# A change to a kernel

A Trainium2 kernel in raw Bass for eight cores. Each change is traced through the code before it is run; then its result is given, and at the end why.

## The inputs

The reference program's inputs, by name, type and shape, before any split over the cores:

~~~text
L0_attn_x: float32 [8, 2048, 1024]
L0_attn_W_in: float32 [1024, 3072]
L0_attn_b_in: float32 [3072]
L0_attn_k0: float32 [1, 1024, 128]
L0_attn_k1: float32 [1, 1024, 128]
L0_attn_gamma: float32 [1024]
L0_attn_beta: float32 [1024]
L0_attn_W_out: float32 [1024, 1024]
L0_attn_b_out: float32 [1024]
L0_ffn_enc_W: float32 [1024, 2048]
L0_ffn_enc_b: float32 [2048]
L0_ffn_s2c_W: float32 [2048, 64]
L0_ffn_s2c_b: float32 [64]
L0_ffn_rW1: float32 [64, 64]
L0_ffn_rb1: float32 [64]
L0_ffn_rW2: float32 [64, 8]
L0_ffn_rb2: float32 [8]
L0_ffn_We1: float32 [8, 64, 1024]
L0_ffn_be1: float32 [8, 1024]
L0_ffn_We2: float32 [8, 1024, 64]
L0_ffn_be2: float32 [8, 64]
L0_ffn_c2s_W: float32 [64, 2048]
L0_ffn_c2s_b: float32 [2048]
L0_ffn_dec_W: float32 [2048, 1024]
L0_ffn_dec_b: float32 [1024]
L0_ffn_ln_g: float32 [1024]
L0_ffn_ln_b: float32 [1024]
~~~

## The kernel

This version passes the check below. Parts that the changes do not touch are left out, as marked.

~~~python
import math
import numpy as np
import concourse.bass as bass
import concourse.mybir as mybir
from concourse.bass_utils import run_bass_kernel_spmd
F32 = mybir.dt.float32
BF16 = mybir.dt.bfloat16
Alu = mybir.AluOpType
Act = mybir.ActivationFunctionType
AX = mybir.AxisListType.X
D = 1024
CH = 128
TQ = 512
NTQ = TQ // CH
class Ticks:
    def __init__(self, nc, known):
        self.nc, self.known = nc, known
        self.sems, self.count, self.value = {}, {}, {}
    def sem(self, name):
        if name not in self.sems:
            self.sems[name] = self.nc.alloc_semaphore(name)
        return self.sems[name]
    def _up(self, by, name, key):
        self.count[name] = self.count.get(name, 0) + by
        assert (name, key) not in self.value, (name, key)
        self.value[name, key] = self.count[name]
        return self.sem(name), by
    def up(self, name, *key):
        return self._up(1, name, key)
    def dma(self, name, *key):
        return self._up(16, name, key)
    def at(self, name, *key):
        if self.known is None:
            return self.sem(name), 1
        return self.sem(name), self.known[name, key]
    def all(self, name):
        return self.sem(name), 1 if self.known is None else self.known[name, "all"]
    def table(self):
        out = dict(self.value)
        for name, n in self.count.items():
            out[name, "all"] = n
        return out
def make_consts():
# ... lines 44 to 46 left out
    F = np.stack([np.cos(ang), np.sin(ang)])
    G = np.stack([np.cos(ang).T, np.sin(ang).T]) / 128.0
# ... lines 49 to 55 left out
SHAPES = [
# ... lines 57 to 70 left out
WEIGHTS = [n for n, _ in SHAPES]
BANK_OF = {1: 0, 6: 0, 7: 0, 4: 0, 2: 1, 5: 2, 3: 2}
OPENS = (1, 2, 5)
T_OF = {4: 3, 5: 0, 6: 1, 7: 2}
B_OF = {1: (0, 0), 2: (1, 0), 3: (1, 1)}
READ_BEFORE = {6: "a", 7: "b", 4: "c", 3: "C22"}
LATE = (2, 3, 0, 1)
NR = 7
K1 = 1024
EPS = 1e-5
def in_turn(n):
    out = [(0, 1)]
    for g in range(n):
        out += [(g, 2), (g, 6), (g, 5), (g, 7)]
        if g + 1 < n:
            out.append((g + 1, 1))
        out += [(g, 4), (g, 3)]
    return out
def side_by_side():
    return [(g, p) for p in (1, 2, 6, 5, 7, 4, 3) for g in range(2)]
def out_order():
    return [(g, p) for p in (1, 5, 2, 6, 7, 4, 3) for g in range(2)]
def enc_order():
    out = [(0, 1), (0, 2), (1, 1), (1, 2), (0, 6), (0, 5), (0, 7), (1, 6), (0, 4), (0, 3), (1, 5), (1, 7)]
    return out + [(2, 1), (1, 4), (1, 3)] + in_turn(4)[15:]
def plain_slots():
    return [(i, s, j, th) for i in range(3) for s in range(2) for j in range(2) for th in range(2)]
PROJ = ("v", "x1", "x2")
SPIKES, SPIKE_SLOT = [], []
# ... lines 100 to 103 left out
QUADS = {}
# ... lines 105 to 133 left out
def _build(T, known):
    NQ = T // TQ
    nc = bass.Bass("TRN2", target_bir_lowering=False)
    ticks = Ticks(nc, known)
    up, dma, at, every = ticks.up, ticks.dma, ticks.at, ticks.all
    dx = nc.dram_tensor("x", [T, D], F32, kind="ExternalInput").ap()
    dy = nc.dram_tensor("y", [T, D], F32, kind="ExternalOutput").ap()
    dw = {n: nc.dram_tensor(n, s, F32, kind="ExternalInput").ap() for n, s in SHAPES}
    dcF = nc.dram_tensor("cF", [2, 128, 128], F32, kind="ExternalInput").ap()
    dcG = nc.dram_tensor("cG", [2, 128, 128], F32, kind="ExternalInput").ap()
    dcI = nc.dram_tensor("cI", [128, 128], F32, kind="ExternalInput").ap()
    dcJ = nc.dram_tensor("cJ", [128, 128], F32, kind="ExternalInput").ap()
    tw = nc.dram_tensor("tw", [4 * len(QUADS), 128, K1], F32, kind="Internal").ap()
    zcar = nc.dram_tensor("zcar", [4, 128, 2, 512], F32, kind="Internal").ap()
    gdram = nc.dram_tensor("gdram", [2, 8, 512], F32, kind="Internal").ap()
    def sb(name, p, cols):
        return nc.alloc_sbuf_tensor(name, [p, cols], F32).ap()
# ... lines 151 to 165 left out
    s_half = sb("s_half", 128, 4)
# ... lines 167 to 173 left out
    s_gA = sb("s_gA", 128, 8)
    s_bA = sb("s_bA", 128, 8)
# ... lines 176 to 179 left out
    pb = [nc.alloc_psum_tensor("pb%d" % i, [128, 512], F32).ap() for i in range(8)]
    F_R, F_I, G_R, G_I, IDENT, JOIN = (s_cons[:, i * 128:(i + 1) * 128] for i in range(6))
    CHUNKS = chunk_order(NQ)
    SLOT = {key: n for n, key in enumerate(CHUNKS)}
    A_OF = {1: 0, 2: 1, 3: 6, 4: 3, 5: 4, 6: 5, 7: 2}
    A5_OF = {1: 0, 2: 1, 3: 1, 4: 3, 5: 4, 6: 0, 7: 2}
    OUT_OF = {1: 2, 2: 3, 3: 3, 4: 1, 5: 4, 6: 2, 7: 0}
    def operand(kind, pr):
        if kind in PROJ:
            return s_m[:, A_OF[pr] * 1024:][:, 0:1024]
        if kind == "enc":
            return s_r2[:, A_OF[pr] * 1024:][:, 0:1024]
        if kind == "out":
            return s_r2[:, OUT_OF[pr] * 1024:][:, 0:1024]
        return s_m[:, A5_OF[pr] * 2048:][:, 0:2048]
    def blk(buf, n, size=1024):
        return buf[:, n * size:(n + 1) * size]
    def v_of(h):
        return s_m[:, 7168:9216] if h == 0 else s_u[:, 2048:4096]
    def x1_of(h):
        return s_m[:, 9216:11264] if h == 0 else s_u[:, 0:2048]
    s_small = s_m[:, 10240:11264]
    def utile(t):
        return s_u[:, t * D:(t + 1) * D]
    def xs(n):
        return s_cv[:, n * 1024:(n + 1) * 1024]
    s_lng, s_lnb, s_decb = xs(2), xs(3), xs(4)
    def cvset(u, m):
        return s_cv[:, (u % 3) * 2048 + m * 512:][:, 0:512]
    def part(bank):
        return bank[:, :].rearrange("p (t c) -> p t c", c=256)
    def tmp(bset, n):
        return s_abc[:, bset * 1536 + n * 512:][:, 0:512]
    def dst(kind, g, th, s):
        if kind == "x2":
            return blk(s_r2, 2 * th + g)[:, s * 512:(s + 1) * 512].rearrange("p (t c) -> p t c", c=256)
        if kind in ("v", "x1"):
            buf = (v_of if kind == "v" else x1_of)(g).rearrange("p (t d) -> p t d", d=512)
            return buf[:, 2 * th:2 * th + 2, s * 256:(s + 1) * 256]
        buf = s_u.rearrange("p (t d) -> p t d", d=D)
        if kind == "out":
            th = 1 - th
        return buf[:, 2 * th:2 * th + 2, g * 512 + s * 256:][:, :, 0:256]
    def bias(kind, g, th, s):
        if kind == "x2":
            return s_b2[:, 4 * g + 2 * s:4 * g + 2 * s + 2].unsqueeze(2).broadcast_to([128, 2, 256])
        if kind in ("v", "x1"):
            col = (0 if kind == "v" else 512) + s * 256
            return s_bias[:, col:col + 256].unsqueeze(1).broadcast_to([128, 2, 256])
        if kind == "out":
            return dst(kind, g, th, s)
        return s_decb[:, g * 512 + s * 256:][:, 0:256].unsqueeze(1).broadcast_to([128, 2, 256])
    def weights(kind):
        if kind in PROJ:
            return dw["L0_attn_W_in"][:, PROJ.index(kind) * D:(PROJ.index(kind) + 1) * D], 1024
        if kind == "out":
            return dw["L0_attn_W_out"], 1024
        if kind == "enc":
            return dw["L0_ffn_enc_W"], 1024
        return dw["L0_ffn_dec_W"], 2048
    def quarter(kind, g, i, j, sub):
        w, k = weights(kind)
        r = i * (k // 2) + sub * 512
        c = g * 512 + j * 256
        return w[r:r + 512, c:c + 256].rearrange("(kc p) m -> p kc m", p=128)
    def as_chunk(ap):
        return ap.rearrange("p (kc m) -> p kc m", m=256)
    def stat(name, t):
        o = (("ln12", "ln3", "ln4", "ln5", "ln6").index(name) * 4 + t) * 24
        return lambda lo, hi: s_st[:, o + lo:o + hi]
    def ksp(cj, part_, h):
        return s_ksp[:, cj * 2048 + part_ * 1024 + h * 512:][:, 0:512]
# ... lines 252 to 255 left out
    MHALF, ZERO = s_half[:, 0:2], s_half[:, 2:3]
    def home(n):
        if n >= 6:
            return [utile(t) for t in range(NTQ)]
        return [blk(s_hb, i) for i in range(3)] + [s_g]
    def staging(m):
        return s_m[:, 4096 + m * 1024:][:, 0:1024] if m < 3 else blk(s_r2, 6)
    SUMMED = [("out", g, 0) for g in range(2)] + [("enc", g, 0) for g in range(4)]
    SUMMED += [("dec", g, j) for g in range(2) for j in range(2)]
    def blocks_in(eng, n):
        kind, g, sub = SUMMED[n]
        for m, (i, j) in enumerate(((0, 0), (0, 1), (1, 0), (1, 1))):
            eng.dma_start(as_chunk(home(n)[m]), quarter(kind, g, i, j, sub)).then_inc(*dma("tw_in", n, m))
    def sums_out(eng, n):
        b11, b12, b21, b22 = home(n)
        quad = QUADS[SUMMED[n]]
        eng.wait_ge(*at("qsum", n))
        for m, src in enumerate((b11, b22, b12, b21)):
            eng.dma_start(tw[4 * quad + m], src).then_inc(*dma("tw_out%d" % quad, m))
    def c2s_bank(f, n, e):
        return 3 * (n % 2) + e if f + 1 == NQ else 6 + e
    def after_slot(n):
        out = []
        for j in range(NTQ):
            for name, at_ in (("st5", 6 * j + 4), ("ap5", 6 * j + 5), ("st6", 6 * j + 7), ("ap6", 6 * j + 8),
                              ("out", 6 * j + 9)):
                if at_ == n:
                    out.append((name, LATE[j]))
            for name, at_ in (("st12", 6 * j + 1), ("ap12", 6 * j + 2), ("turn0", 6 * j + 3), ("turn1", 6 * j + 4)):
                if at_ == n:
                    out.append((name, j))
        return out
    def per_e(a):
        return a.unsqueeze(2).broadcast_to([128, 4, 8])
    def sync_program(sp):
        def load(key):
            n = SLOT[key]
            kind, s, g, pr, sub = key
            if n >= NR:
                old = CHUNKS[n - NR]
                if old[0] in ("we1", "we2"):
                    sp.wait_ge(*at(old[0], old[1], 8 * old[2] + 7))
                elif old[0] == "dec":
                    sp.wait_ge(*at("mm", *old[:4], old[4]))
                elif old[0] in PROJ and old[1] == 0:
                    sp.wait_ge(*at("mm", old[0], 0, old[2], old[3], 1))
                    sp.wait_ge(*at("tw", old[0], old[2]))
                else:
                    sp.wait_ge(*at("mm", *old[:4], 0))
            buf, sem = s_ring[n % NR], dma("ring%d" % (n % NR), *key)
            if kind == "we1":
                sp.dma_start(buf[:, :], dw["L0_ffn_We1"][2 * g:2 * g + 2].rearrange("e k h -> (e k) h")).then_inc(*sem)
            elif kind == "we2":
                sp.dma_start(buf.rearrange("p (e hc m) -> p e hc m", e=2, m=64),
                             dw["L0_ffn_We2"][2 * g:2 * g + 2].rearrange("e (hc p) m -> p e hc m", p=128)
                             ).then_inc(*sem)
            elif kind in PROJ and s == 0:
                sp.dma_start(as_chunk(buf), quarter(kind, g, pr[0], pr[1], 0)).then_inc(*sem)
            elif pr in B_OF:
                sp.dma_start(as_chunk(buf), quarter(kind, g, *B_OF[pr], sub)).then_inc(*sem)
            else:
                if s == (1 if kind in PROJ else 0):
                    sp.wait_ge(*every("tw_out%d" % QUADS[kind, g, sub]))
                sp.dma_start(buf[:, :], tw[4 * QUADS[kind, g, sub] + T_OF[pr]]).then_inc(*sem)
        def rows(q, t):
            return dx[q * TQ + t * 128:q * TQ + (t + 1) * 128, :]
        def carry_in(a, h, cj):
            sp.wait_ge(*at("spill%d%d" % (h, cj), a - 1))
            if cj == 0:
                if h == 0 and a >= 2:
                    sp.wait_ge(*at("ev", "dec", a - 2, 1, "C12"))
                if h == 1:
                    sp.wait_ge(*at("inv", a, 0, 5))
                    sp.wait_ge(*at("w", a, 0, 6))
                to = s_cv[:, 4096:6144].rearrange("p (m c) -> p m c", c=512)[:, 0:3:2, :]
            else:
                to = s_abc[:, 1536:2560].rearrange("p (m c) -> p m c", c=512)
            sp.dma_start(to, zcar[2 * h + cj]).then_inc(*dma("carry%d%d" % (h, cj), a))
        def bias_in(a, h):
            if a or h:
                sp.wait_ge(*(at("ev", "x1", a, 0, "C12" if a else "C22") if h else at("bout", a - 1, 3)))
            for i in range(2):
                col = i * D + h * 512
                sp.dma_start(s_bias[:, i * 512:(i + 1) * 512],
                             dw["L0_attn_b_in"][col:col + 512].unsqueeze(0).broadcast_to([128, 512])
                             ).then_inc(*dma("bias%d" % i, a, h))
        def gates_in(f, pair):
            if pair == 0:
                sp.wait_ge(*at("gdram", f))
            if pair >= 2:
                sp.wait_ge(*at("o_ev", f, pair - 2))
            elif f:
                sp.wait_ge(*at("o_ev", f - 1, pair + 2))
            else:
                sp.wait_ge(*every("tw_out%d" % QUADS["enc", 3, 0]))
            for e in range(2):
                row = gdram[f % 2, 2 * pair + e:2 * pair + e + 1, :].broadcast_to([64, 512])
                sp.dma_start(s_g[64 * e:64 * e + 64, (pair % 2) * 512:(pair % 2 + 1) * 512], row
                             ).then_inc(*dma("gates%d" % (pair % 2), f, pair, e))
        sp.dma_start(IDENT, dcI[:, :]).then_inc(*dma("ident"))
        for t in range(NTQ):
            sp.dma_start(utile(t), rows(0, t)).then_inc(*dma("x%d" % t, 0))
        for p in range(-1, NQ):
            f, a = p, p + 1
            if f >= 0:
                for i, (g, pr) in enumerate(enc_order()):
                    if a < NQ and i in (1, 3, 14, 20):
# ... lines 363 to 365 left out
                        else:
                            sp.wait_ge(*at("tp_xf", f, t, 7))
                        sp.dma_start(xs(t % 2), rows(a, t)).then_inc(*dma("x%d" % t, a))
                    if f == 0 and i in (6, 14, 21):
                        n = (6, 14, 21).index(i)
                        if n:
                            sp.wait_ge(*every("tw_out%d" % QUADS[SUMMED[5 + n]]))
                        else:
                            sp.wait_ge(*at("app", "ln4", 0, 3))
                            for t in range(NTQ):
                                sp.wait_ge(*at("x1out%d" % t, 0))
# ... lines 377 to 420 left out
            if f >= 0:
# ... lines 422 to 425 left out
                sp.dma_start(s_small[0:64, :], dw["L0_ffn_c2s_W"][:, 0:1024]
                             ).then_inc(*dma("c2sw", f, 0))
                sp.dma_start(s_small[64:128, :], dw["L0_ffn_c2s_W"][:, 1024:2048]
                             ).then_inc(*dma("c2sw", f, 1))
            if a < NQ:
                for i, (g, pr) in enumerate(out_order()):
                    if i == 3:
                        sp.wait_ge(*at("ev", "x1", a, 1, "C12" if a else "C22"))
                        sp.dma_start(s_bias[:, :], dw["L0_attn_b_out"].unsqueeze(0).broadcast_to([128, 1024])
                                     ).then_inc(*dma("bo", a))
                        sp.wait_ge(*at("fwd", a, 1, 3))
                        for t in range(2, 4):
# ... lines 438 to 476 left out
    def tensor_program(pe):
# ... lines 478 to 528 left out
        def turn_xn(a, t, half):
            src = utile(t) if a == 0 else xs(t % 2)
            bank = pb[6 + half] if a == 0 else pb[7]
            if half == 0:
                pe.wait_ge(*at("app", "xn", a, t))
            if a == 0 and t:
                pe.wait_ge(*at("xn_dv" if half else "xn_at", a, t - 1, 4 * half + 3))
            elif a and half:
                pe.wait_ge(*at("xn_at", a, t, 3))
            elif a and t:
                pe.wait_ge(*at("xn_at", a, t - 1, 7))
            for k in range(4):
                kc = 4 * half + k
                pe.transpose(bank[:, k * 128:(k + 1) * 128], src[:, kc * 128:(kc + 1) * 128], IDENT
                             ).then_inc(*up("tp_xn", a, t, kc))
        def turn_xf(a, t):
            for half in range(2):
                if half == 0:
                    pe.wait_ge(*at("app", "ln4", a, t))
                if t:
                    pe.wait_ge(*at("xf_at", a, t - 1, half))
                for k in range(4):
                    kc = 4 * half + k
                    pe.transpose(pb[6 + half][:, k * 128:(k + 1) * 128], xs(t)[:, kc * 128:(kc + 1) * 128], IDENT
                                 ).then_inc(*up("tp_xf", a, t, kc))
        def s2c(f, g, th, s):
            buf = blk(s_hb, SPIKES.index((g, th, s)) % 6, 512)
            pe.wait_ge(*at("sig", f, g, th, s))
            for c in range(2):
                n = g * 4 + 2 * s + c
                mm = pe.matmul(pb[6][64 * c:64 * c + 64, th * 256:(th + 1) * 256],
                               s_small[:, n * 64:(n + 1) * 64], buf[:, c * 256:(c + 1) * 256],
                               start=(g, th, s) == SPIKES[0], stop=(g, th, s) == SPIKES[-1],
                               tile_position=(0, 64 * c), skip_group_check=True)
            if (g, th, s) == SPIKES[-1]:
                mm.then_inc(*up("s2c", f))
            else:
                mm.then_inc(*up("s2c_part", f, g, th, s))
        def join(f):
            pe.wait_ge(*at("part", f))
            pe.matmul(pb[7][:, :], JOIN, s_tmp[:, :], start=True, stop=True).then_inc(*up("join", f))
        def hidden(f):
            pe.wait_ge(*at("cont", f))
            pe.matmul(pb[6][0:64, :], s_rw1[:, :], s_cont[0:64, :], start=True, stop=True).then_inc(*up("rw1", f))
        def logits(f):
            pe.wait_ge(*at("tanh", f))
            for t in range(NTQ):
                mm = pe.matmul(pb[7][:, t * 8:(t + 1) * 8], s_of[0:64, t * 128:(t + 1) * 128], s_rw2[:, :],
                               start=True, stop=True, skip_group_check=True)
            mm.then_inc(*up("rw2", f))
        def turn_gates(f):
            pe.wait_ge(*at("chosen", f))
            for t in range(NTQ):
                mm = pe.transpose(pb[6][0:8, t * 128:(t + 1) * 128], s_gt[:, t * 8:(t + 1) * 8], IDENT)
            mm.then_inc(*up("gates_tp", f))
        def forward(a, h, u):
# ... lines 585 to 598 left out
            pe.matmul(pb[4][:, :], F_R, src, start=True, stop=True)
            pe.matmul(pb[5][:, :], F_I, src, start=True, stop=True).then_inc(*up("fwd", a, h, u))
        def inverse(a, h, u):
            cj, i = u // 4, u % 4
# ... lines 603 to 609 left out
            if cj == 0:
                pe.matmul(pb[7][:, :], G_R, wr, start=True, stop=False)
                pe.matmul(pb[7][:, :], G_I, wi, start=False, stop=True).then_inc(*up("inv", a, h, u))
            else:
                for c in range(4):
# ... lines 615 to 619 left out
        def first_layer(f, n):
            pair, hc = n // 8, n % 8
            c = SLOT["we1", f, pair, 0, 0]
            if hc == 0:
                pe.wait_ge(*at("ring%d" % (c % NR), *CHUNKS[c]))
            if n >= 2:
                pe.wait_ge(*at("relu", f, n - 2))
            for e in range(2):
                mm = pe.matmul(pb[2 * (n % 2) + e][:, :], s_ring[c % NR][64 * e:64 * e + 64, hc * 128:(hc + 1) * 128],
                               s_cont[64 * e:64 * e + 64, :], start=True, stop=True, tile_position=(64 * e, 0))
            mm.then_inc(*up("we1", f, n))
        def second_layer(f, n):
            pair, hc = n // 8, n % 8
            c = SLOT["we2", f, pair, 0, 0]
            if hc == 0:
                pe.wait_ge(*at("ring%d" % (c % NR), *CHUNKS[c]))
                if pair:
                    pe.wait_ge(*at("o_ev", f, pair - 1))
            pe.wait_ge(*at("relu", f, n))
            for e in range(2):
# ... lines 640 to 643 left out
        def join_of(f):
            pe.wait_ge(*at("of", f, 3))
            pe.matmul(pb[6][:, :], JOIN, s_of[:, :], start=True, stop=True).then_inc(*up("join_of", f))
        def c2s(f, n):
            if n == 0:
# ... lines 649 to 660 left out
        def turn_taps(cj):
            if cj == 0:
                pe.wait_ge(*every("setup"))
            for c in range(8):
                mm = pe.transpose(pb[4 + 2 * cj + c // 4][:, (c % 4) * 128:(c % 4 + 1) * 128],
                                  s_cv[:, cj * 1024 + c * 128:cj * 1024 + (c + 1) * 128], IDENT)
                if c % 4 == 3:
                    mm.then_inc(*up("taps_tp", cj, c // 4))
        def spectra(cj, half):
            pe.wait_ge(*at("taps_ev", 1, 1))
            if cj or half:
                pe.wait_ge(*at("kev", cj - (half == 0), 1 - half, 1))
            rhs = s_cv[:, 2048 + cj * 1024 + half * 512:][:, 0:512]
            pe.matmul(pb[4][:, :], F_R, rhs, start=True, stop=True)
            pe.matmul(pb[5][:, :], F_I, rhs, start=True, stop=True).then_inc(*up("kfwd", cj, half))
        pe.wait_ge(*at("ident"))
        for t in range(2):
            turn_xn(0, t, 0)
            turn_xn(0, t, 1)
        for p in range(-1, NQ):
            f, a = p, p + 1
            if f >= 0:
                ready = 0
                for n, (g, pr) in enumerate(enc_order()):
# ... lines 685 to 692 left out
                            waits = (at("sig", f, g - 2, 1, 0), at("ev", *before, "C11"), at("ev", *before, "C12"))
                    elif g == 0 and pr in (6, 5, 7, 3):
                        waits = (at("xfS", f, {6: "S2", 5: "S1", 7: "S3", 3: "S4"}[pr]),)
                    product("enc", f, g, pr, g % 2, *waits)
                    if n == 0:
                        pe.wait_ge(*at("s2cw", f))
                        pe.wait_ge(*every("setup2"))
                    if f == 0 and n in (1, 2):
                        turn_xf(0, n + 1)
                    if n == 3:
                        pe.wait_ge(*at("xf_at", f, 3, 1))
                    if n >= 3:
                        while ready < len(SPIKES) and SPIKE_SLOT[ready] + 2 <= n:
                            s2c(f, *SPIKES[ready])
                            ready += 1
                    for what, t in after_slot(n):
                        if a < NQ and what in ("turn0", "turn1"):
                            turn_xn(a, t, int(what[4]))
                tail = SPIKES[ready:]
            for h in range(2):
                if a == 0:
                    for n, (i, s, j, th) in enumerate(plain_slots()):
                        if n < 4 and h == 0:
                            pe.wait_ge(*at("xn_dv" if j else "xn_at", 0, 2 * th + 1, 4 * j + 3))
                        if j == 0 and th == 0 and (h or n >= 8):
                            ib, sb_ = divmod((i * 2 + s - 2) % 6, 2)
                            pe.wait_ge(*at("ev", PROJ[ib], 0, h if n >= 8 else 0, ("C21", "C22")[sb_]))
                        plain(i, h, s, j, th)
# ... lines 721 to 848 left out
    def vector_program(dv):
        def evict(kind, s, g, step):
            bset = PROJ.index(kind) % 2 if kind in PROJ else g % 2
            sub = 1 if kind == "dec" else 0
            X, Y, Z = (part(pb[3 * bset + i]) for i in range(3))
# ... lines 854 to 868 left out
        def evict_enc(f, g, step):
            bset = g % 2
            kept = tmp(bset, {"C11": 0, "C12": 1, "C22": 2}[step])
            bank = pb[3 * bset + (1 if step == "C11" else 2)]
            dv.wait_ge(*at("aev", "enc", f, g, {"C11": "a", "C12": "b", "C22": "c"}[step]))
            dv.wait_ge(*at("mm", "enc", f, g, {"C11": 2, "C12": 3, "C22": 7}[step], 0))
            dv.tensor_tensor(kept, kept, bank[:, :], Alu.add).then_inc(*up("ev", "enc", f, g, step))
        def evict_plain(i, h, s, th):
            kind = PROJ[i]
            dv.wait_ge(*at("mm", kind, 0, h, (1, s), th))
            dv.tensor_tensor(dst(kind, h, th, s), part(pb[2 * s + th]), bias(kind, h, th, s), Alu.add
                             ).then_inc(*up("ev", kind, 0, h, ("C11", "C12", "C21", "C22")[2 * th + s]))
        def stats(name, s, t, src):
            st = stat(name, t)
            dv.bn_stats(st(0, 6), src[:, 0:512])
            dv.bn_stats(st(6, 12), src[:, 512:1024])
            dv.drain()
            dv.bn_aggr(st(12, 14), st(0, 12))
            dv.drain()
            if name == "ln12":
                dv.tensor_scalar(st(15, 16), st(13, 14), 1.0 + EPS, EPS * EPS, Alu.mult, Alu.add)
            dv.tensor_scalar(st(14, 15), st(13, 14), EPS, None, Alu.add)
            dv.tensor_scalar(st(20, 21), st(12, 13), -1.0, None, Alu.mult).then_inc(*up("st_" + name, s, t))
# ... lines 892 to 915 left out
        def taps_turned(cj, half):
            dv.wait_ge(*at("taps_tp", cj, half))
            dv.tensor_copy(s_cv[:, 2048 + cj * 1024 + half * 512:][:, 0:512], pb[4 + 2 * cj + half][:, :]
                           ).then_inc(*up("taps_ev", cj, half))
        def spectra(cj, half):
            dv.wait_ge(*at("kfwd", cj, half))
            for part_ in range(2):
                dv.tensor_copy(ksp(cj, part_, half), pb[4 + part_][:, :]).then_inc(*up("kev", cj, half, part_))
# ... lines 924 to 941 left out
        def gate(a, h, u):
            cj, i = u // 4, u % 4
            dv.wait_ge(*at("inv", a, h, u))
            dv.drain()
            if cj == 0:
                x1 = x1_of(h)[:, i * 512:(i + 1) * 512]
                dv.tensor_tensor(x1, pb[7][:, :], x1, Alu.mult).then_inc(*up("gate", a, h, u))
            else:
                x2 = blk(s_r2, 2 * (i // 2) + h).rearrange("p (c q) -> p c q", q=256)
                x2 = x2[:, :, (i % 2) * 128:(i % 2 + 1) * 128]
                dv.tensor_tensor(x2, pb[7].rearrange("p (c t) -> p c t", t=128), x2, Alu.mult
                                 ).then_inc(*up("gate", a, h, u))
        def weigh(f, pair):
            dv.wait_ge(*at("we2", f, 8 * pair + 7))
            dv.wait_ge(*at("gates%d" % (pair % 2), f, pair, 1))
            gates = s_g[:, (pair % 2) * 512:(pair % 2 + 1) * 512]
            to = s_of if pair == 0 else s_tmp
            dv.drain()
            dv.scalar_tensor_tensor(to[:, :], pb[6][:, :], s_be2[:, pair:pair + 1], gates, Alu.add, Alu.mult
                                    ).then_inc(*up("o_ev", f, pair))
            if pair:
                dv.drain()
                dv.tensor_tensor(s_of[:, :], s_of[:, :], s_tmp[:, :], Alu.add).then_inc(*up("of", f, pair))
        def route(f):
            dv.wait_ge(*at("rw2", f))
            dv.tensor_tensor(lg3, pb[7][:, 0:32].rearrange("p (t e) -> p t e", e=8),
                             s_rb2.unsqueeze(1).broadcast_to([128, 4, 8]), Alu.add)
            dv.drain()
            dv.tensor_reduce(M1, lg3, AX, Alu.max)
            dv.drain()
            dv.tensor_tensor(lg3, lg3, per_e(M1), Alu.subtract).then_inc(*up("shifted", f))
# ... lines 973 to 989 left out
        def sums(buf, size, name, key, which, blocks):
            for m in which:
                to, left, right, op = blocks[m]
                dv.drain()
                dv.tensor_tensor(blk(buf, to, size), blk(buf, left, size), blk(buf, right, size), op
                                 ).then_inc(*up(name, key, m))
        SEVEN = {"S1": (4, 2, 3, Alu.add), "S2": (5, 4, 0, Alu.subtract), "S3": (2, 0, 2, Alu.subtract),
                 "S4": (6, 1, 5, Alu.subtract)}
        FIVE = {"S1": (4, 0, 1, Alu.add), "S3": (0, 2, 0, Alu.subtract), "S2": (2, 4, 2, Alu.subtract),
                "S4": (3, 3, 2, Alu.subtract)}
        STEPS = {1: ("a",), 2: ("C11",), 6: ("b",), 5: (), 7: ("c", "C22"), 4: ("C21",), 3: ("C12",)}
        def residual(a, t):
            dv.wait_ge(*at("app", "ln3", a, t))
            dv.wait_ge(*at("xr%d" % t, a))
            dv.tensor_tensor(utile(t), utile(t), xs(t), Alu.add).then_inc(*up("res1", a, t))
            dv.drain()
            stats("ln4", a, t, utile(t))
# ... lines 1007 to 1019 left out
        def last_affine(t):
            f, st, u = NQ - 1, stat("ln5", t), utile(t)
            dv.wait_ge(*at("rs_ln5", f, t))
            dv.wait_ge(*at("lngb", f - 1, 1))
            dv.scalar_tensor_tensor(u, u, st(20, 21), s_lng, Alu.add, Alu.mult)
            dv.drain()
            dv.scalar_tensor_tensor(u, u, st(16, 17), s_lnb, Alu.mult, Alu.add)
            dv.drain()
            stats("ln6", f, t, u)
        def last_norm(t):
            f, st = NQ - 1, stat("ln6", t)
            dv.wait_ge(*at("rs_ln6", f, t))
            dv.tensor_scalar(utile(t), utile(t), st(20, 21), st(16, 17), Alu.add, Alu.mult
                             ).then_inc(*up("last", t))
        for t in range(NTQ):
            dv.wait_ge(*at("x%d" % t, 0))
            stats("ln12", 0, t, utile(t))
        dv.wait_ge(*at("gb", 1))
        for t in range(NTQ):
            to = blk(s_m, 2 * (t // 2) + 1)
            dv.wait_ge(*at("tp_xn", 0, t, 7))
            for kc in range(4, 8):
                dv.tensor_scalar(to[:, (kc - 4) * 256 + (t % 2) * 128:][:, 0:128],
                                 pb[7][:, (kc - 4) * 128:(kc - 3) * 128], s_gA[:, kc:kc + 1], s_bA[:, kc:kc + 1],
                                 Alu.mult, Alu.add).then_inc(*up("xn_dv", 0, t, kc))
        for p in range(-1, NQ):
            f, a = p, p + 1
            if f >= 0:
                for n, (g, pr) in enumerate(enc_order()):
                    for step in STEPS[pr]:
                        if step in ("C11", "C22", "C12"):
                            evict_enc(f, g, step)
                    for what, t in after_slot(n):
                        if f >= 1 and what == "st5":
                            dv.wait_ge(*at("sigd", f - 1, t))
                            stats("ln5", f - 1, t, utile(t))
                        if f >= 1 and what == "st6":
                            dv.wait_ge(*at("aff", f - 1, t))
                            stats("ln6", f - 1, t, utile(t))
                        if a < NQ and what == "st12":
                            dv.wait_ge(*at("x%d" % t, a))
                            stats("ln12", a, t, xs(t % 2))
                    if a < NQ and n == 24:
                        dv.wait_ge(*at("xn_at", a, 3, 7))
                        if f == 0:
# ... lines 1065 to 1069 left out
            for h in range(2):
                if a < NQ:
                    for i in range(2):
                        dv.wait_ge(*at("bias%d" % i, a, h))
                if a == 0:
                    if h == 1:
# ... lines 1076 to 1161 left out
                            stats("ln3", a, t, utile(t))
# ... lines 1163 to 1168 left out
                    stats("ln3", a, t, utile(t))
# ... lines 1170 to 1172 left out
            if f >= 0:
                dv.wait_ge(*at("decb", f if a < NQ else f - 1))
                for n, (g, pr) in enumerate(side_by_side()):
                    if n == 2:
                        for t in (0, 1):
                            if a < NQ:
                                dv.wait_ge(*at("x1out%d" % t, a))
                                dv.wait_ge(*at("app", "ln4", a, t))
                            else:
                                dv.wait_ge(*at("yout%d" % t, f - 1))
                    if n == 8:
                        for t in (2, 3):
                            if a < NQ:
                                dv.wait_ge(*at("x1out%d" % t, a))
                                dv.wait_ge(*at("app", "ln4", a, t))
                            else:
                                dv.wait_ge(*at("yout%d" % t, f - 1))
# ... lines 1190 to 1226 left out
    def scalar_program(ac):
        def normed(name, s, t, to, src, n=0):
            st = stat(name, t)
            ac.wait_ge(*at("rs_" + name, s, t))
            return ac.activation(to, src, Act.Identity, bias=st(18 + n, 19 + n), scale=st(16 + n, 17 + n))
        def xn_turned(a, t, half):
            for k in range(4):
                kc = 4 * half + k
                bank = pb[6 + half] if a == 0 else pb[7]
                to = blk(s_m, 2 * (t // 2) + half)[:, k * 256 + (t % 2) * 128:][:, 0:128]
                ac.wait_ge(*at("tp_xn", a, t, 4 * half + 3))
                ac.activation(to, bank[:, k * 128:(k + 1) * 128], Act.Identity, bias=s_bA[:, kc:kc + 1],
                              scale=s_gA[:, kc:kc + 1]).then_inc(*up("xn_at", a, t, kc))
        def xf_turned(a, t):
            for half in range(2):
                to = blk(s_r2, 2 * (t // 2) + half).rearrange("p (c q) -> p c q", q=256)
                to = to[:, :, (t % 2) * 128:(t % 2 + 1) * 128]
                ac.wait_ge(*at("tp_xf", a, t, 4 * half + 3))
                ac.copy(to, pb[6 + half].rearrange("p (c t) -> p c t", t=128)).then_inc(*up("xf_at", a, t, half))
        def kept_enc(f, g, step):
            n = {"a": 0, "b": 1, "c": 2}[step]
            ac.wait_ge(*at("mm", "enc", f, g, {"a": 1, "b": 6, "c": 7}[step], 0))
            ac.copy(tmp(g % 2, n), pb[3 * (g % 2)][:, :]).then_inc(*up("aev", "enc", f, g, step))
        def spikes(f, g, th, s):
            n = SPIKES.index((g, th, s))
            buf = blk(s_hb, n % 6, 512)
            if th == 1 and s == 0:
                ac.wait_ge(*at("mm", "enc", f, g, 4, 0))
                src = pb[3 * (g % 2)]
            else:
                ac.wait_ge(*at("ev", "enc", f, g, {(0, 0): "C11", (1, 1): "C22", (0, 1): "C12"}[th, s]))
                src = tmp(g % 2, {(0, 0): 0, (1, 1): 2, (0, 1): 1}[th, s])
            if n >= 6:
                ac.wait_ge(*at("s2c_part", f, *SPIKES[n - 6]))
            for c in range(2):
                m = 4 * g + 2 * s + c
                act = ac.activation(buf[:, c * 256:(c + 1) * 256], src[:, c * 256:(c + 1) * 256], Act.Sigmoid,
                                    bias=s_encb[:, m:m + 1])
            act.then_inc(*up("sig", f, g, th, s))
        def relu(f, n):
            pair, hc = n // 8, n % 8
            ac.wait_ge(*at("we1", f, n))
            if n >= 3:
                ac.wait_ge(*at("we2", f, n - 3))
            for e in range(2):
                m = (2 * pair + e) * 8 + hc
                act = ac.activation(blk(s_hb, (n % 3) * 2 + e, 512), pb[2 * (n % 2) + e][:, :], Act.Relu,
                                    bias=s_be1[:, m:m + 1])
            act.then_inc(*up("relu", f, n))
        def spikes_c2s(f, n):
            ac.wait_ge(*at("c2s_mm", f, n))
            to = s_m[:, 0:8192].rearrange("p (th kh q) -> p th kh q", th=2, kh=2)
            for e in range(2):
                ac.activation(to[:, :, e, n * 256:(n + 1) * 256], part(pb[c2s_bank(f, n, e)]), Act.Sigmoid,
                              bias=s_c2sb[:, 8 * e + n:8 * e + n + 1]).then_inc(*up("c2s", f, 2 * n + e))
        def rows(q, t):
            return dy[q * TQ + t * 128:q * TQ + (t + 1) * 128, :]
        def store_x1(a, t):
            ac.wait_ge(*at("res1", a, t))
            ac.dma_start(rows(a, t), utile(t)).then_inc(*dma("x1out%d" % t, a))
        def z_of(a, t):
            ac.wait_ge(*at("z%d" % t, a))
            normed("ln12", a, t, utile(t), utile(t)).then_inc(*up("app", "z", a, t))
        def sigmoid_dec(f, t):
            ac.wait_ge(*at("ev", "dec", f, 1, "C21" if t >= 2 else "C12"))
            ac.activation(utile(t), utile(t), Act.Sigmoid, bias=ZERO).then_inc(*up("sigd", f, t))
        def route(f):
            ac.wait_ge(*at("rw1", f))
            ac.activation(s_of[0:64, :], pb[6][0:64, :], Act.Tanh, bias=s_rb1[:, 0:1]).then_inc(*up("tanh", f))
            ac.wait_ge(*at("shifted", f))
            ac.activation(s_gt[:, 32:64], s_gt[:, 0:32], Act.Exp, bias=ZERO).then_inc(*up("exp", f))
        def content(f):
            ac.wait_ge(*at("s2c", f))
            ac.copy(s_tmp[:, :], pb[6][:, :]).then_inc(*up("part", f))
            ac.wait_ge(*at("join", f))
            ac.activation(s_cont[:, :], pb[7][:, :], Act.Identity, bias=s_s2cb[:, 0:1]).then_inc(*up("cont", f))
        def proj_sums_out(i, h):
            quad = QUADS[PROJ[i], h, 0]
            ac.wait_ge(*at("tw", PROJ[i], h))
            for m in range(4):
                ac.dma_start(tw[4 * quad + m], staging(m)).then_inc(*dma("tw_out%d" % quad, m))
        def blocks_when_free(n):
            ac.wait_ge(*every("tw_out%d" % QUADS[SUMMED[n - 1]]))
            blocks_in(ac, n)
        def gates_out(f):
            ac.wait_ge(*at("gates_ev", f))
            ac.dma_start(gdram[f % 2], s_tmp[0:8, :]).then_inc(*dma("gdram", f))
        def load(dst_, src, sem):
            ac.dma_start(dst_, src).then_inc(*dma(sem, dst_.tensor.name, dst_.offset))
        ac.wait_ge(*at("memset"))
        for t in range(NTQ):
            normed("ln12", 0, t, utile(t), utile(t), 1).then_inc(*up("app", "xn", 0, t))
            if t == 0:
                ac.wait_ge(*at("gb", 1))
            xn_turned(0, t, 0)
        load(s_cons[:, 0:256].rearrange("p (s b) -> p s b", b=128), dcF.rearrange("s p b -> p s b"), "setup")
        for cj, k in enumerate(("L0_attn_k0", "L0_attn_k1")):
            load(s_cv[:, cj * 1024:(cj + 1) * 1024].rearrange("p (c t) -> p c t", t=128),
                 dw[k][0].rearrange("(c p) t -> p c t", p=128), "setup")
        load(s_cons[:, 256:512].rearrange("p (s b) -> p s b", b=128), dcG.rearrange("s p b -> p s b"), "setup")
        load(s_cons[:, 640:768], dcJ[:, :], "setup")
        for p in range(-1, NQ):
            f, a = p, p + 1
            if f >= 0:
                for n, (g, pr) in enumerate(enc_order()):
                    if f == 0 and n == 0:
                        ac.wait_ge(*every("setup2"))
                        ac.wait_ge(*every("tw_out%d" % QUADS[SUMMED[5]]))
                    if pr == 1:
                        kept_enc(f, g, "a")
                    if pr == 2:
                        spikes(f, g, 0, 0)
                    if pr == 6:
                        kept_enc(f, g, "b")
                    if pr == 7:
                        kept_enc(f, g, "c")
                        spikes(f, g, 1, 1)
                    if pr == 4:
                        spikes(f, g, 1, 0)
                    if pr == 3:
                        spikes(f, g, 0, 1)
                    for what, t in after_slot(n):
                        if f >= 1 and what == "st5":
                            sigmoid_dec(f - 1, t)
                        if f >= 1 and what == "ap5":
                            normed("ln5", f - 1, t, utile(t), utile(t)).then_inc(*up("app", "ln5", f - 1, t))
                        if f >= 1 and what == "ap6":
                            normed("ln6", f - 1, t, utile(t), utile(t)).then_inc(*up("app", "ln6", f - 1, t))
                        if a < NQ and what == "ap12":
                            normed("ln12", a, t, xs(t % 2), xs(t % 2), 1).then_inc(*up("app", "xn", a, t))
                        if a < NQ and what in ("turn0", "turn1"):
                            xn_turned(a, t, int(what[4]))
            for h in range(2):
                if a == 0 and h == 0:
# ... lines 1361 to 1392 left out
                sums_out(ac, 5)
            if f >= 0:
                ac.wait_ge(*at("join_of", f))
                ac.copy(s_tmp[:, :], pb[6][:, :]).then_inc(*up("of2", f))
                for n in range(8):
                    spikes_c2s(f, n)
            if a < NQ:
                for t in ((0, 1) if a == 0 else range(NTQ)):
                    normed("ln3", a, t, utile(t), utile(t)).then_inc(*up("app", "ln3", a, t))
                for t in (0, 1):
                    store_x1(a, t)
                    normed("ln4", a, t, xs(t), utile(t)).then_inc(*up("app", "ln4", a, t))
                if a == 0:
                    for t in (2, 3):
                        normed("ln3", a, t, utile(t), utile(t)).then_inc(*up("app", "ln3", a, t))
                    for t in (0, 1):
                        xf_turned(a, t)
                for t in (2, 3):
                    store_x1(a, t)
                    normed("ln4", a, t, xs(t), utile(t)).then_inc(*up("app", "ln4", a, t))
                for t in ((2, 3) if a == 0 else range(NTQ)):
                    xf_turned(a, t)
        f = NQ - 1
        def sigmoid_part(t, q, lo, hi, *done):
            ac.wait_ge(*at("ev", "dec", f, *done))
            u = utile(t)[:, lo:hi]
            ac.activation(u, u, Act.Sigmoid, bias=ZERO).then_inc(*up("sigq", f, t, q))
        for t in (2, 3):
            sigmoid_dec(f, t)
# ... lines 1422 to 1427 left out
    def gpsimd_program(gp):
# ... lines 1429 to 1441 left out
        def power(name, s, t):
            st = stat(name, t)
            k = 2 if name == "ln12" else 1
            gp.wait_ge(*at("st_" + name, s, t))
            gp.tensor_tensor(st(16, 16 + k), st(14, 14 + k), MHALF[:, 0:k], Alu.pow)
            gp.drain()
            gp.tensor_tensor(st(18, 18 + k), st(16, 16 + k), st(20, 21).broadcast_to([128, k]), Alu.mult
                             ).then_inc(*up("rs_" + name, s, t))
        def combine(a, h, u):
# ... lines 1451 to 1469 left out
            if i == 3 and a + 1 < NQ:
                z = blk(s_cv, u % 3, 2048).rearrange("p (m c) -> p m c", c=512)[:, 0:3:2, :]
                gp.dma_start(zcar[2 * h + cj], z).then_inc(*dma("spill%d%d" % (h, cj), a))
        def add_bout(a, t):
            gp.wait_ge(*at("app", "z", a, t))
            gp.wait_ge(*at("bo", a))
            gp.tensor_tensor(utile(t), utile(t), s_bias[:, :], Alu.add).then_inc(*up("bout", a, t))
        def affine(f, t):
            fl = f if f + 1 < NQ else f - 1
            gp.wait_ge(*at("app", "ln5", f, t))
            gp.wait_ge(*at("lngb", fl, 1))
            gp.tensor_tensor(utile(t), utile(t), s_lng, Alu.mult)
            gp.drain()
            gp.tensor_tensor(utile(t), utile(t), s_lnb, Alu.add).then_inc(*up("aff", f, t))
        def last_power(name, t):
            st = stat(name, t)
            gp.wait_ge(*at("st_" + name, NQ - 1, t))
            gp.tensor_tensor(st(16, 17), st(14, 15), MHALF[:, 0:1], Alu.pow).then_inc(*up("rs_" + name, NQ - 1, t))
        def store_y(f, t):
            gp.wait_ge(*(at("app", "ln6", f, t) if f + 1 < NQ else at("last", t)))
            gp.wait_ge(*at("x1out%d" % t, f))
            gp.dma_start(dy[f * TQ + t * 128:f * TQ + (t + 1) * 128, :], utile(t), accum_op=Alu.add
                         ).then_inc(*dma("yout%d" % t, f))
        def sum_dec(f, m):
            to, left, right, op = {"S1": (4, 2, 3, Alu.add), "S3": (2, 0, 2, Alu.subtract),
                                   "S2": (0, 4, 0, Alu.subtract), "S4": (1, 1, 0, Alu.subtract)}[m]
            gp.drain()
            for half in range(2):
                to_, left_, right_ = (blk(s_m, x, 2048)[:, half * 1024:(half + 1) * 1024] for x in (to, left, right))
                sum_ = gp.tensor_tensor(to_, left_, right_, op)
            sum_.then_inc(*up("dS", f, m))
        def load(dst_, src):
            gp.dma_start(dst_, src, allow_slow_non_contiguous=True).then_inc(*dma("setup2", dst_.tensor.name, dst_.offset))
        gp.memset(MHALF, -0.5)
        gp.memset(ZERO, 0.0).then_inc(*up("memset"))
        gp.drain()
        for i, (to, name) in enumerate(((s_gA, "L0_attn_gamma"), (s_bA, "L0_attn_beta"))):
            gp.dma_start(to[:, :], dw[name].rearrange("(kc p) -> p kc", p=128), allow_slow_non_contiguous=True
                         ).then_inc(*dma("gb", i))
        for t in range(NTQ):
            power("ln12", 0, t)
        load(s_b2[:, :], dw["L0_attn_b_in"][2048:3072].rearrange("(c p) -> p c", p=128))
        load(s_encb[:, :], dw["L0_ffn_enc_b"].rearrange("(mc p) -> p mc", p=128))
        load(s_c2sb[:, :], dw["L0_ffn_c2s_b"].rearrange("(mc p) -> p mc", p=128))
        load(s_be1[:, :], dw["L0_ffn_be1"].rearrange("e (mc p) -> p e mc", p=128))
        load(s_rw1[:, :], dw["L0_ffn_rW1"][:, :])
        load(s_rw2[:, :], dw["L0_ffn_rW2"][:, :])
        load(s_rb1[:, :], dw["L0_ffn_rb1"].unsqueeze(1))
        load(s_rb2[:, :], dw["L0_ffn_rb2"].unsqueeze(0).broadcast_to([128, 8]))
        for e in range(2):
            load(s_be2[64 * e:64 * e + 64, :], dw["L0_ffn_be2"].rearrange("(pair e) m -> e m pair", e=2)[e])
# ... lines 1521 to 1526 left out
            if u in (0, 1, 5, 6):
                sum_part(2 + u // 5, 2 * (u % 5))
                sum_part(2 + u // 5, 2 * (u % 5) + 1)
        for u in range(8):
            combine(0, 1, u)
            if u in (3, 4):
                sum_part(4, 2 * (u - 3))
                sum_part(4, 2 * (u - 3) + 1)
        for p in range(-1, NQ):
            f, a = p, p + 1
            if f >= 0:
                for n in range(len(enc_order())):
                    for what, t in after_slot(n):
                        if f >= 1 and what == "st5":
                            power("ln5", f - 1, t)
                        if f >= 1 and what == "ap5":
                            affine(f - 1, t)
                        if f >= 1 and what == "st6":
                            power("ln6", f - 1, t)
                        if f >= 1 and what == "out":
                            store_y(f - 1, t)
                        if a < NQ and what == "st12":
                            power("ln12", a, t)
                    if f == 0 and n in (6, 14, 21):
                        for m in range(4):
# ... lines 1552 to 1602 left out
def build_nc(T):
    _, table = _build(T, None)
    return _build(T, table)[0]
_CACHE = {}
def kernel(**inputs):
    x = np.ascontiguousarray(np.asarray(inputs["L0_attn_x"], dtype=np.float32))
    B, T, D_ = x.shape
# ... lines 1610 to 1620 left out
~~~

## The check

Each version is built for the chip and then run in the instruction-level simulator with its race detector on. The run must end, and the outputs must be finite and agree with the reference within bounds. A version can fail by a data race, a semaphore race, a deadlock, NaN or inf, wrong values, a read of memory that it has not written, or a refusal by the build. The simulator fills memory that was never written with NaN and refuses most reads of bytes that still belong to an earlier tile.

## Change 1, to the kernel above

~~~diff
--- before.py
+++ after.py
@@ -274,15 +274,16 @@
             eng.dma_start(tw[4 * quad + m], src).then_inc(*dma("tw_out%d" % quad, m))
     def c2s_bank(f, n, e):
         return 3 * (n % 2) + e if f + 1 == NQ else 6 + e
-    def after_slot(n):
+    def after_slot(f, n):
         out = []
+        late = 3 if f == 0 else 0
         for j in range(NTQ):
             for name, at_ in (("st5", 6 * j + 4), ("ap5", 6 * j + 5), ("st6", 6 * j + 7), ("ap6", 6 * j + 8),
                               ("out", 6 * j + 9)):
                 if at_ == n:
                     out.append((name, LATE[j]))
             for name, at_ in (("st12", 6 * j + 1), ("ap12", 6 * j + 2), ("turn0", 6 * j + 3), ("turn1", 6 * j + 4)):
-                if at_ == n:
+                if at_ + late == n:
                     out.append((name, j))
         return out
     def per_e(a):
@@ -702,10 +703,10 @@
                     if n == 3:
                         pe.wait_ge(*at("xf_at", f, 3, 1))
                     if n >= 3:
-                        while ready < len(SPIKES) and SPIKE_SLOT[ready] + 2 <= n:
+                        while ready < len(SPIKES) and SPIKE_SLOT[ready] + (4 if f == 0 and n < 9 else 2) <= n:
                             s2c(f, *SPIKES[ready])
                             ready += 1
-                    for what, t in after_slot(n):
+                    for what, t in after_slot(f, n):
                         if a < NQ and what in ("turn0", "turn1"):
                             turn_xn(a, t, int(what[4]))
                 tail = SPIKES[ready:]
@@ -1049,7 +1050,7 @@
                     for step in STEPS[pr]:
                         if step in ("C11", "C22", "C12"):
                             evict_enc(f, g, step)
-                    for what, t in after_slot(n):
+                    for what, t in after_slot(f, n):
                         if f >= 1 and what == "st5":
                             dv.wait_ge(*at("sigd", f - 1, t))
                             stats("ln5", f - 1, t, utile(t))
@@ -1313,12 +1314,18 @@
             ac.dma_start(gdram[f % 2], s_tmp[0:8, :]).then_inc(*dma("gdram", f))
         def load(dst_, src, sem):
             ac.dma_start(dst_, src).then_inc(*dma(sem, dst_.tensor.name, dst_.offset))
+        for i, (to, name) in enumerate(((s_gA, "L0_attn_gamma"), (s_bA, "L0_attn_beta"))):
+            ac.dma_start(to[:, :], dw[name].rearrange("(kc p) -> p kc", p=128), allow_slow_non_contiguous=True
+                         ).then_inc(*dma("gb", i))
         ac.wait_ge(*at("memset"))
-        for t in range(NTQ):
-            normed("ln12", 0, t, utile(t), utile(t), 1).then_inc(*up("app", "xn", 0, t))
-            if t == 0:
+        ac.activation(s_half[:, 3:4], ZERO, Act.Identity, bias=ZERO)
+        for pair in range(2):
+            for t in (2 * pair, 2 * pair + 1):
+                normed("ln12", 0, t, utile(t), utile(t), 1).then_inc(*up("app", "xn", 0, t))
+            if pair == 0:
                 ac.wait_ge(*at("gb", 1))
-            xn_turned(0, t, 0)
+            for t in (2 * pair, 2 * pair + 1):
+                xn_turned(0, t, 0)
         load(s_cons[:, 0:256].rearrange("p (s b) -> p s b", b=128), dcF.rearrange("s p b -> p s b"), "setup")
         for cj, k in enumerate(("L0_attn_k0", "L0_attn_k1")):
             load(s_cv[:, cj * 1024:(cj + 1) * 1024].rearrange("p (c t) -> p c t", t=128),
@@ -1345,7 +1352,7 @@
                         spikes(f, g, 1, 0)
                     if pr == 3:
                         spikes(f, g, 0, 1)
-                    for what, t in after_slot(n):
+                    for what, t in after_slot(f, n):
                         if f >= 1 and what == "st5":
                             sigmoid_dec(f - 1, t)
                         if f >= 1 and what == "ap5":
@@ -1402,11 +1409,12 @@
                 for t in (0, 1):
                     store_x1(a, t)
                     normed("ln4", a, t, xs(t), utile(t)).then_inc(*up("app", "ln4", a, t))
+                    if a == 0 and t == 0:
+                        xf_turned(0, 0)
                 if a == 0:
-                    for t in (2, 3):
-                        normed("ln3", a, t, utile(t), utile(t)).then_inc(*up("app", "ln3", a, t))
-                    for t in (0, 1):
-                        xf_turned(a, t)
+                    normed("ln3", 0, 2, utile(2), utile(2)).then_inc(*up("app", "ln3", 0, 2))
+                    xf_turned(0, 1)
+                    normed("ln3", 0, 3, utile(3), utile(3)).then_inc(*up("app", "ln3", 0, 3))
                 for t in (2, 3):
                     store_x1(a, t)
                     normed("ln4", a, t, xs(t), utile(t)).then_inc(*up("app", "ln4", a, t))
@@ -1503,9 +1511,6 @@
         gp.memset(MHALF, -0.5)
         gp.memset(ZERO, 0.0).then_inc(*up("memset"))
         gp.drain()
-        for i, (to, name) in enumerate(((s_gA, "L0_attn_gamma"), (s_bA, "L0_attn_beta"))):
-            gp.dma_start(to[:, :], dw[name].rearrange("(kc p) -> p kc", p=128), allow_slow_non_contiguous=True
-                         ).then_inc(*dma("gb", i))
         for t in range(NTQ):
             power("ln12", 0, t)
         load(s_b2[:, :], dw["L0_attn_b_in"][2048:3072].rearrange("(c p) -> p c", p=128))
@@ -1536,7 +1541,7 @@
             f, a = p, p + 1
             if f >= 0:
                 for n in range(len(enc_order())):
-                    for what, t in after_slot(n):
+                    for what, t in after_slot(f, n):
                         if f >= 1 and what == "st5":
                             power("ln5", f - 1, t)
                         if f >= 1 and what == "ap5":
~~~

### Trace

1. The diff, hunk by hunk.
   - `after_slot(f, n)`: for `f == 0` the names st12, ap12, turn0 and turn1 come three slots later. The st5, ap5, st6, ap6 and out slots stay.
   - Tensor: for `f == 0` and `n < 9` the lag of `s2c` goes from 2 to 4 slots (bank 6, `s_hb`). The `after_slot` call gains `f`.
   - Vector: only the `after_slot` call changes.
   - Scalar start: the two `gb` loads move here (`s_gA`, `s_bA`). A warm-up `activation` writes `s_half[:, 3:4]`. `normed` and `xn_turned` go in pairs of `t`.
   - Scalar encoder loop: the `after_slot` call changes.
   - Scalar end of pass: for `a == 0`, `xf_turned(0, 0)` and `xf_turned(0, 1)` are interleaved with the ln3 and ln4 `normed` calls.
   - Gpsimd: the `gb` loads are removed and the `after_slot` call changes.

2. The new slots need `enc_order()` by number. `in_turn(4)` has 1 + 7·3 + 6 = 28 entries, and the order is 15 printed entries plus entries 15 to 27, so n runs 0 to 27. The tail is 15 (2,2), 16 (2,6), 17 (2,5), 18 (2,7), 19 (3,1), 20 (2,4), 21 (2,3), 22 (3,2), 23 (3,6), 24 (3,5), 25 (3,7), 26 (3,4), 27 (3,3).
   With `late = 3` the events at `f == 0` are as follows, with those of j=1 at 10, 11, 12, 13.
   - j=0: st12 at 4, ap12 at 5, turn0 at 6, turn1 at 7.
   - j=2: 16, 17, 18, 19.
   - j=3: 22, 23, 24, 25.
   All lie below 28, so none falls off the loop and every named tick is still issued. The old last slot was turn1 of j=3 at 22.

3. Does a user of the turned tiles have a fixed slot that did not move? The vector loop holds `if a < NQ and n == 24:` followed by `dv.wait_ge(*at("xn_at", a, 3, 7))`. No hunk touches these lines. Formerly the tick came from slot 22, before 24. At `f == 0`, `a == 1` it now comes from slot 25: `xn_turned(a, 3, 1)` in the scalar program, with `kc = 7`.
   A vector wait at slot 24 on a scalar event of slot 25 is not a cycle by itself, because the engines run separately. The question is whether scalar can reach the end of slot 25 while vector stands at 24.

4. Scalar at slot 25 handles (3,7), so `pr == 7`. It runs `kept_enc(f, g, "c")`, then `spikes(f, g, 1, 1)`, and only afterwards the `after_slot` loop that calls `xn_turned(1, 3, 1)`.
   In `spikes` with `th = 1, s = 1` the first branch (`th == 1 and s == 0`) is not taken. The else branch executes `ac.wait_ge(*at("ev", "enc", f, g, ...))` with key (1, 1), which is "C22", for f = 0 and g = 3.

5. Who raises `ev, enc, 0, 3, C22`? Only `evict_enc(f, g, "C22")` in the vector program. `STEPS[7]` is `("c", "C22")`, so it is called at the slot with pr 7, which is n = 25 for g = 3. `STEPS[5]` is `()`, so slot 24 evicts nothing.
   Vector therefore meets the wait at the end of slot 24 before it issues the C22 eviction.

6. Could the vector wait be met early by another increment? `xn_at` counts one per `xn_turned` step. Pass a=0 gives 4 tiles × 4 = 16, since its second halves are `xn_dv`. Pass a=1 gives 4 × 8 = 32. The key (1, 3, 7) is the last of pass 1, value 48.
   Before slot 25's `xn_turned(1, 3, 1)` the scalar queue has raised 16 + 24 + 4 = 44. The value 48 needs the four steps that follow `spikes(0, 3, 1, 1)`.
   The Trainium skill's VectorE and ScalarE material in the PSUM page says that these queues are strict FIFO, so neither engine steps past its wait. The finding is a closed cycle: vector at slot 24 waits for scalar's `xn_at`, and scalar at slot 25 waits for vector's C22.

7. Is the branch taken at all? It needs `a = 1 < NQ`. The program is written for several quarters: `last_affine` waits on `at("lngb", f - 1, 1)` with `f = NQ - 1`, and `affine` uses `f - 1` when `f + 1 == NQ`. With NQ = 1 these keys would name pass -1. So NQ is at least 2 and p = 0 has both f = 0 and a = 1. The table-building pass only records counts, so it does not find the cycle.

8. The lag of `s2c`. `spikes` number 6 and up waits for `s2c_part` of six earlier. For spikes in slots below 9 the lag is 4, and at n = 9 the old rule lets the `while` catch up. The list `SPIKES` is left out, so the exact slots are not settled here. No failure is shown by the printed lines.

9. The `xs` buffers. The loads of tiles 2 and 3 for a = 1 are at sync slots 14 and 20, with some waits left out. Turn1 of t = 0 and t = 1 end at slots 7 and 13, ahead of those places in program order, so the printed slots give no inversion there.

10. The start. `memset` is raised by the write of `ZERO`, and the warm-up waits for it before reading `ZERO`. Its target, column 3 of the four-column `s_half`, overlaps neither `MHALF` (0:2) nor `ZERO` (2:3).
    Tensor's `turn_xn(0, 1, 0)` waits on `xn_at` (0, 0, 3), which scalar gives after `normed` of t = 1. That `normed` depends only on `rs_ln12`, from `power`. Pair 0 thus closes.
    `gb` keeps its two keys, and its readers wait on `at("gb", 1)`. Both loads share one semaphore, but the value 32 needs both in full, so the total is safe.

11. `xf_turned(0, 0)` now stands ahead of `normed` for ln4 of t = 1 and of ln3 for t = 2 and 3. It needs `tp_xf` (0, 0, 7). `turn_xf` needs `app ln4 (0, 0)`, which scalar has already issued. The tensor position of that call is left out, so nothing more follows.

12. Ranking: the cycle of steps 3 to 7 is present on every schedule, because each side is an in-order queue and the awaited increment has one producer. Nothing printed earlier in the run fails with certainty. The forecast is that pass p = 0 stops near encoder slot 24, with vector, scalar and then the remaining engines waiting for ever.

Verdict before the run: it deadlocks (chance of passing: 3 in 100).

### Result

The version deadlocked.

~~~text
DeadlockException: Deadlock detected!
simulate(): machine quiescent with 5 timeline(s) still parked — deadlock:
  Core 0: ACT waits for DVE, DVE waits for ACT.
  Core 0: ACT is stuck at I-9745 (EventSemaphore, just before kernel.py:1264): ev (Sem112) is 48 and must be >= 49. DVE I-7372 (TensorTensor, kernel.py:876) would add 1, but comes 11 instructions after I-7361, where DVE is stuck; 261 more instructions would add to it.
  Core 0: DVE is stuck at I-7361 (EventSemaphore, just after kernel.py:892): xn_at (Sem103) is 44 and must be >= 48. ACT I-9750 (Activation, kernel.py:1239) would add 1, but comes 5 instructions after I-9745, where ACT is stuck; 67 more instructions would add to it.
  Core 0: PE is stuck at I-1287 (EventSemaphore, just before kernel.py:497): ev (Sem112) is 48 and must be >= 49. DVE I-7372 (TensorTensor, kernel.py:876) would add 1, but comes 11 instructions after I-7361, where DVE is stuck; 261 more instructions would add to it.
  Core 0: PL is stuck at I-11294 (EventSemaphore, just before kernel.py:1462): mul (Sem120) is 16 and must be >= 17. DVE I-7465 (TensorTensor, kernel.py:942) would add 1, but comes 104 instructions after I-7361, where DVE is stuck; 47 more instructions would add to it.
  Core 0: SP is stuck at I-12313 (EventSemaphore, just before kernel.py:320): mm (Sem106) is 89 and must be >= 90. PE I-1296 (Matmult, kernel.py:497) would add 1, but comes 9 instructions after I-1287, where PE is stuck; 364 more instructions would add to it.
~~~

## Trying a fix

Steps 3 to 7 found this cycle: DVE's `xn_at` stands at 44 of 48, ACT's `ev` at 48 of 49. `late` moved `xn_turned(1, 3, 1)` to slot 25, but its reader stayed at 24. The reader must follow C22 of slot 25, for `f == 0` only.

~~~diff
--- before.py
+++ after.py
@@ -1061,5 +1061,5 @@
                             dv.wait_ge(*at("x%d" % t, a))
                             stats("ln12", a, t, xs(t % 2))
-                    if a < NQ and n == 24:
+                    if a < NQ and n == (25 if f == 0 else 24):
                         dv.wait_ge(*at("xn_at", a, 3, 7))
                         if f == 0:
~~~

At slot 25 DVE issues C22 before it waits, so ACT can run its spikes and the four turned copies, raising `xn_at` to 48. PE turns that tile after its slot 25 product, and later passes keep slot 24. The guarded block runs once per pass as before, so counts hold. Its body is partly left out: another engine that needs its sums before slot 25, or a race first exposed beyond the stop, remains possible. Chance of passing: 87 in 100.

The patched version failed with a data race.

~~~text
RaceCondition: Single-core race (core 0)
READ(s_m) without proper synchronization with prior op WRITE(s_m) which is Activation instruction #178, but this READ is only synchronized with Activation instructions through #177.
Prior Instruction I-9712 : ACT Activation out=[dt.float32@s_m_set+3072:[[11264, 128], [1, 128]]] in=[dt.float32@pb7_set:[[512, 128], [1, 128]], dt.float32@s_bA_set+4:[[8, 128], [1, 1]], dt.float32@s_gA_set+4:[[8, 128], [1, 1]], 0] func=ActivationFunctionType.Identity  update:S[xn_at]++1
Current Instruction I-7362 : DVE TensorTensor out=[dt.float32@s_m_set+4096:[[11264, 128], [1, 1024]]] in=[dt.float32@s_m_set+2048:[[11264, 128], [1, 1024]], dt.float32@s_m_set+3072:[[11264, 128], [1, 1024]]] op=AluOpType.add  update:S[xnS]++1
~~~

### A second try, on top of the first

The run shows that the first cause, the cycle, was right and that its patch fell short. DVE no longer stops at slot 24, but I-7362, the `xnS` addition S1, reads `s_m` blocks 2 and 3. It is not ordered after ACT's I-9712, which is tile 2, `kc = 4`, by offset 3072 and bias column 4. C22 took I-7372 after the wait at I-7361; I-7362 so soon means that S1 stayed in slot 24. Likely a left-out line among 1065 to 1069 issues it under its own test of `n`, so moving the wait left S1 ahead of it. The wait must return to 24, and its tick must come by ACT's slot 24. With `late = 2`, turn1 of j=3 falls at 3 + 21 = 24, pr 5, where ACT has no eviction to await. The left-out sums are not printed, so they are not touched here.

~~~diff
--- before.py
+++ after.py
@@ -277,5 +277,5 @@
     def after_slot(f, n):
         out = []
-        late = 3 if f == 0 else 0
+        late = 2 if f == 0 else 0
         for j in range(NTQ):
             for name, at_ in (("st5", 6 * j + 4), ("ap5", 6 * j + 5), ("st6", 6 * j + 7), ("ap6", 6 * j + 8),
@@ -1061,5 +1061,5 @@
                             dv.wait_ge(*at("x%d" % t, a))
                             stats("ln12", a, t, xs(t % 2))
-                    if a < NQ and n == (25 if f == 0 else 24):
+                    if a < NQ and n == 24:
                         dv.wait_ge(*at("xn_at", a, 3, 7))
                         if f == 0:
~~~

The last tile takes slots 21 to 24. ACT turns it in slot 24 needing nothing from DVE's slot 25, so `xn_at` reaches 48 and the wait again stands before S1. In the deadlocked run PE got past its slot 24 with DVE held there, which speaks for PE's side. Counts do not change, and the earlier tiles stay between the original and the failing slots. A fault later in the run, hidden so far, is the main risk. Chance of passing: 87 in 100.

The patched version passed the check.

The run confirms that the wait at slot 24 closes once `turn1` of tile 3 also falls there; the patched version was not run on a chip. It cures the fault and gives up one slot of the delay. "The reader must follow C22" holds only while `late` is 3: the passing reader still precedes it. The first try took the sums for part of the guarded block, and the race speaks against that: S1 did not move with the wait. The call that issues S1 is not printed; moving all the sums of that place with the wait might also do, but was not tried. In the second try the slot of `turn1` for j=3 is 22 + 2 = 24, not "3 + 21".

## Why change 1 failed

The deciding rule is in the code: each engine waits in program order for an increment that only the other issues later. The PSUM page's strict FIFO for both queues agrees, so a chip would likely hang too (not run). In the first kernel slot 22 protected the same wait. The first try's race adds a rule: the wait has to stay ahead of the additions that read the turned tiles.

The trace in hindsight. The forecast was right, and by the true cause. Steps 3 to 6 decided it.

Step 8 is false in "For spikes in slots below 9 the lag is 4": the code tests the current `n < 9`, so a spike of slot 6 goes at n = 9 with lag 3, and one of slot 8 at n = 10 with lag 2 (slot 7 is (1,6), where scalar calls no `spikes`).

Steps 8, 9 and 11 rested partly on left-out lines. The patched version keeps those hunks apart from the value of `late`, so in the simulator the `s2c` lag, the `xs` loads (at `late = 2`) and the `xf_turned` order close together; on a chip they are not run. The race of the first try came from its own moved wait, not from a second fault of the change.

To carry over. When a shared slot schedule is shifted, look for waits pinned to a literal slot number, as `n == 24` here, and check that the shifted producer is still issued before its engine waits for something the pinned engine does later. Before moving such a wait instead, find every reader that it protects.
